# Producing the second copy of the split queries (`q_high`) by an on-chip DMA instead of a second ScalarE pass

A Trainium2 kernel in raw Bass, reviewed for correctness before it was run.

## The reference

~~~python
import numpy as np
import jax
import jax.numpy as jnp
def _softmax(x, axis=-1):
    return jax.nn.softmax(x, axis=axis)
def _gelu(x):
    return jax.nn.gelu(x, approximate=True)
def _silu(x):
    return jax.nn.silu(x)
def _sigmoid(x):
    return jax.nn.sigmoid(x)
def _layernorm(x, axis=-1, eps=1e-05):
    m = jnp.mean(x, axis=axis, keepdims=True)
    v = jnp.var(x, axis=axis, keepdims=True)
    return (x - m) / jnp.sqrt(v + eps)
def _scatter_add(tgt, idx, src, axis=0):
    return tgt.at[idx].add(src)
def _segment_sum(src, seg, n):
    return jax.ops.segment_sum(src, seg, n)
kernel_name = 'mk_xattn_seq_d1_seqx_r4_006ec0'
def setup_inputs(seed: int=0):
    np.random.seed(seed)
    _w = jnp.asarray
    def _rec_inputs():
        import jax
        import jax.numpy as jnp
        _rk = jax.random.key(seed)
        x = -0.0002928 + 1 * jax.random.normal(jax.random.fold_in(_rk, 1), (16, 256, 256), jnp.float32)
        _lenS = 256 - jax.random.randint(jax.random.fold_in(_rk, 7), (16,), 0, max(1, 256 // 4) + 1, jnp.int32)
        _lenS2 = 77 - jax.random.randint(jax.random.fold_in(_rk, 8), (16,), 0, max(1, 77 // 4) + 1, jnp.int32)
        _ctx_1024P = jax.random.normal(jax.random.fold_in(_rk, 11), (16, 16, 256), jnp.float32)
        _ctx_1024c = jax.random.dirichlet(jax.random.fold_in(_rk, 511), 0.3 * jnp.ones((16,), jnp.float32), (16, 77))
        _ctx_1024t = jnp.einsum('bsk,bkd->bsd', _ctx_1024c, _ctx_1024P)
        _ctx_1024t = _ctx_1024t * jax.lax.rsqrt(jnp.mean(jnp.square(_ctx_1024t)) + 1e-12) * 0.953939
        ctx_1024 = -1.39393e-06 + 0.999914 * (_ctx_1024t + 0.3 * jax.random.normal(jax.random.fold_in(_rk, 611), (16, 77, 256), jnp.float32))
        return (x, ctx_1024)
    x, ctx_1024 = _rec_inputs()
    def _L0_xattn_setup():
        import jax, jax.numpy as jnp
        import numpy as np
        D_MODEL = 256
        N_HEADS = 16
        D_K = D_MODEL // N_HEADS
        LN_EPS = 1e-05
        def _attention(query, key_value, W_qkv, b_qkv, W_o, b_o, ln_gamma, ln_beta):
            B, Sq, _ = query.shape
            Skv = key_value.shape[1]
            Wq, Wk, Wv = (W_qkv[:D_MODEL], W_qkv[D_MODEL:2 * D_MODEL], W_qkv[2 * D_MODEL:])
            bq, bk, bv = (b_qkv[:D_MODEL], b_qkv[D_MODEL:2 * D_MODEL], b_qkv[2 * D_MODEL:])
            Q = (query @ Wq.T + bq).reshape(B, Sq, N_HEADS, D_K).transpose(0, 2, 1, 3)
            K = (key_value @ Wk.T + bk).reshape(B, Skv, N_HEADS, D_K).transpose(0, 2, 1, 3)
            V = (key_value @ Wv.T + bv).reshape(B, Skv, N_HEADS, D_K).transpose(0, 2, 1, 3)
            scores = jnp.einsum('bhqd,bhkd->bhqk', Q.astype(jnp.float32), K.astype(jnp.float32))
            scores = scores / np.sqrt(D_K)
            attn = jax.nn.softmax(scores, axis=-1)
            context = jnp.einsum('bhqk,bhkd->bhqd', attn, V.astype(jnp.float32)).astype(query.dtype)
            context = context.transpose(0, 2, 1, 3).reshape(B, Sq, D_MODEL)
            output = context @ W_o.T + b_o
            x = output + query
            mu = jnp.mean(x, axis=-1, keepdims=True)
            var = jnp.mean(jnp.square(x - mu), axis=-1, keepdims=True)
            return (x - mu) / jnp.sqrt(var + LN_EPS) * ln_gamma + ln_beta
        key = jax.random.key(seed)
        ks = jax.random.split(key, 8)
        B, Sq, Skv = (2, 512, 512)
        scale = 1.0 / np.sqrt(D_MODEL)
        return {'query': jax.random.normal(ks[0], (B, Sq, D_MODEL), dtype=jnp.float32), 'key_value': jax.random.normal(ks[1], (B, Skv, D_MODEL), dtype=jnp.float32), 'W_qkv': jax.random.normal(ks[2], (3 * D_MODEL, D_MODEL), dtype=jnp.float32) * scale, 'b_qkv': jax.random.normal(ks[3], (3 * D_MODEL,), dtype=jnp.float32) * 0.01, 'W_o': jax.random.normal(ks[4], (D_MODEL, D_MODEL), dtype=jnp.float32) * scale, 'b_o': jax.random.normal(ks[5], (D_MODEL,), dtype=jnp.float32) * 0.01, 'ln_gamma': jnp.ones((D_MODEL,), dtype=jnp.float32), 'ln_beta': jnp.zeros((D_MODEL,), dtype=jnp.float32)}
    _L0_xattn_all = _L0_xattn_setup()
    _L0_xattn_in = {k: v for k, v in _L0_xattn_all.items() if k in ('W_qkv', 'b_qkv', 'W_o', 'b_o', 'ln_gamma', 'ln_beta')}
    del _L0_xattn_all
    return {'x': x, 'ctx_1024': ctx_1024, 'L0_xattn_W_qkv': _L0_xattn_in['W_qkv'], 'L0_xattn_b_qkv': _L0_xattn_in['b_qkv'], 'L0_xattn_W_o': _L0_xattn_in['W_o'], 'L0_xattn_b_o': _L0_xattn_in['b_o'], 'L0_xattn_ln_gamma': _L0_xattn_in['ln_gamma'], 'L0_xattn_ln_beta': _L0_xattn_in['ln_beta']}
def reference(x, ctx_1024, L0_xattn_W_qkv, L0_xattn_b_qkv, L0_xattn_W_o, L0_xattn_b_o, L0_xattn_ln_gamma, L0_xattn_ln_beta):
    import jax
    import jax.numpy as jnp
    def _L0_xattn_ref(query, key_value, W_qkv, b_qkv, W_o, b_o, ln_gamma, ln_beta):
        import jax, jax.numpy as jnp
        import numpy as np
        D_MODEL = 256
        N_HEADS = 16
        D_K = D_MODEL // N_HEADS
        LN_EPS = 1e-05
        def _attention(query, key_value, W_qkv, b_qkv, W_o, b_o, ln_gamma, ln_beta):
            B, Sq, _ = query.shape
            Skv = key_value.shape[1]
            Wq, Wk, Wv = (W_qkv[:D_MODEL], W_qkv[D_MODEL:2 * D_MODEL], W_qkv[2 * D_MODEL:])
            bq, bk, bv = (b_qkv[:D_MODEL], b_qkv[D_MODEL:2 * D_MODEL], b_qkv[2 * D_MODEL:])
            Q = (query @ Wq.T + bq).reshape(B, Sq, N_HEADS, D_K).transpose(0, 2, 1, 3)
            K = (key_value @ Wk.T + bk).reshape(B, Skv, N_HEADS, D_K).transpose(0, 2, 1, 3)
            V = (key_value @ Wv.T + bv).reshape(B, Skv, N_HEADS, D_K).transpose(0, 2, 1, 3)
            scores = jnp.einsum('bhqd,bhkd->bhqk', Q.astype(jnp.float32), K.astype(jnp.float32))
            scores = scores / np.sqrt(D_K)
            attn = jax.nn.softmax(scores, axis=-1)
            context = jnp.einsum('bhqk,bhkd->bhqd', attn, V.astype(jnp.float32)).astype(query.dtype)
            context = context.transpose(0, 2, 1, 3).reshape(B, Sq, D_MODEL)
            output = context @ W_o.T + b_o
            x = output + query
            mu = jnp.mean(x, axis=-1, keepdims=True)
            var = jnp.mean(jnp.square(x - mu), axis=-1, keepdims=True)
            return (x - mu) / jnp.sqrt(var + LN_EPS) * ln_gamma + ln_beta
        return _attention(query, key_value, W_qkv, b_qkv, W_o, b_o, ln_gamma, ln_beta)
    x = _L0_xattn_ref(x, ctx_1024, L0_xattn_W_qkv, L0_xattn_b_qkv, L0_xattn_W_o, L0_xattn_b_o, L0_xattn_ln_gamma, L0_xattn_ln_beta)
    return x
_drawn_inputs = setup_inputs
def setup_inputs(seed=0):
    import zlib
    import numpy as np
    out = dict(_drawn_inputs(seed))
    spreads = {'L0_xattn_ln_gamma': (1.0, 0.2), 'L0_xattn_ln_beta': (0.0, 0.1)}
    factors = {'L0_xattn_b_qkv': 6.543, 'L0_xattn_b_o': 6.257}
    for name, (base, spread) in spreads.items():
        noise = np.random.default_rng([zlib.crc32(name.encode()), seed]).standard_normal(out[name].shape)
        drawn = base * np.exp(spread * noise) if base else spread * noise
        out[name] = jnp.asarray(drawn.astype(out[name].dtype))
    for name, factor in factors.items():
        out[name] = (out[name] * factor).astype(out[name].dtype)
    return out
~~~

## The kernel before

This version passed the check below.

Parts that the change does not touch are left out, as marked.

~~~python
import math
from contextlib import ExitStack
import concourse.bass as bass
from concourse import mybir
F32 = mybir.dt.float32
F32R = mybir.dt.float32r
BF16 = mybir.dt.bfloat16
FP16 = mybir.dt.float16
U32 = mybir.dt.uint32
ALU = mybir.AluOpType
ACT = mybir.ActivationFunctionType
AX = mybir.AxisListType
B, SQ, D, SKV, H = 16, 256, 256, 77, 16
DK = D // H
P = 128
HALVES = 2
HH = H // HALVES
KC = D // P
QT = SQ // P
PAIR = 2 * SQ
PACKED = HH * SKV
TILES = -(-PACKED // P)
WIDE = TILES * P
UNITS = HALVES * TILES // 2
DMAX_HEADS = HH // 2
DMAX = QT * HALVES * 2
VW = DK + 1
VP = 3
GROUP = 4
GROUPS = B // GROUP
GK = GROUP * SKV
KSLOTS = 4
PSLOTS = 4
P32SLOTS = 2
MROWS = 32
LOW_TILES = 3
MIX_LOW = SKV * HH // 2 // P * P
MIX_HIGH = -(-SKV * HH // 2 // P) * P
LN_EPS = 1e-5
SCALE = 1.0 / math.sqrt(DK)
EXP_SHIFT = 10 * math.log(2.0)
LAST_STEP = B + 2
# ... lines 43 to 50 left out
SEGMENTS = segments()
NSEG = len(SEGMENTS)
class Step:
    def __init__(self, first):
# ... lines 55 to 63 left out
        self.load_k = s % 2 == 0 and 2 <= s <= B - 4
    def lin(self, a, c, by=1):
        return (a * self.first + c) // by
    def wait(self, eng, sem, a, c, by=1):
        if self.lin(a, c, by) > 0:
            eng.wait_ge(sem, self.lin(a, c, by))
    def batch(self, tensor, back, axis):
        return tensor[self.first - back] if axis == 0 else tensor[:, self.first - back]
# ... lines 72 to 74 left out
def cross_attention_kernel(nc, xT, x, cT, wqT, wkT, wvT, woT, bias_cols, bias_rows, ident,
                           minus_low, minus_high, out):
    ctx = ExitStack()
    with ctx:
        def sb(name, shape, dt, stack=ctx):
            return stack.enter_context(nc.sbuf_tensor(name, shape, dt))
        def sem(name):
            return ctx.enter_context(nc.semaphore(name))
# ... lines 83 to 89 left out
        xT_h, xT_l = sb("xT_h", [P, KC, PAIR], F32R), sb("xT_l", [P, KC, PAIR], F32R)
        q_low = [sb(f"q_low{n}", [P, HALVES, PAIR], F32R) for n in range(2)]
        q_high = [sb(f"q_high{n}", [P, HALVES, PAIR], F32R) for n in range(2)]
        q_lo = [sb(f"q_lo{n}", [P, HALVES, PAIR], F32R) for n in range(2)]
        ident_sb = sb("ident_sb", [P, P], F32)
        cols_sb = sb("cols_sb", [P, 3 * HALVES], F32)
        bq_sb, bk_sb, bv_sb = (cols_sb[:, HALVES * n:HALVES * (n + 1)] for n in range(3))
        rows_sb = sb("rows_sb", [P, 3 * D], F32)
        bo_sb, gamma_sb, beta_sb = (rows_sb[:, D * n:D * (n + 1)] for n in range(3))
        maxima = sb("maxima", [P, QT, MROWS], F32)
        shift, warm = sb("shift", [P, 1], F32), sb("warm", [P, 1], F32)
        recip = sb("recip", [P, HALVES, QT, HH], F32)
# ... lines 102 to 117 left out
        used = 4 * (HALVES * 2 * PAIR + 2 * QT * D + QT * D)
        sb("unused", [P, (2 * B * H * VP * VW - used) // 4], F32)
        p32 = sb("p32", [P, P32SLOTS, 2, SQ], F32)
        p_h, p_l = sb("p_h", [P, PSLOTS, 2, SQ], FP16), sb("p_l", [P, PSLOTS, 2, SQ], FP16)
        ctx_n = sb("ctx_n", [P, QT, D], F32)
        ctx_h, ctx_l = sb("ctx_h", [P, HALVES, SQ], F32R), sb("ctx_l", [P, HALVES, SQ], F32R)
        x_rows = sb("x_rows", [P, 2, QT, D], F32)
        q_mix.append(sb("q_mix1", [P, HALVES, 2, PAIR], F32R))
        def bank(name, shape):
            return ctx.enter_context(nc.psum_tensor(name, shape, F32))
        ps_s = [bank(f"ps_s{n}", [P, 2, SQ]) for n in range(2)]
        ps_acc = [bank(f"ps_acc{n}", [P, 512]) for n in range(2)]
        ps_d = [bank(f"ps_d{n}", [P, 512]) for n in range(2)]
        ps_x = [bank(f"ps_x{n}", [P, 512]) for n in range(2)]
        ld_w = [sem(f"ld_w{n}") for n in range(4)]
        ld_c = [sem(f"ld_c{n}") for n in range(2)]
        ld_cols, ld_rows, ld_ident, ld_minus = sem("ld_cols"), sem("ld_rows"), sem("ld_ident"), sem("ld_minus")
        ld_xT = sem("ld_xT")
        ld_k = [sem(f"ld_k{n}") for n in range(2)]
        ld_twin = [sem(f"ld_twin{n}") for n in range(2)]
        ld_mix = [sem(f"ld_mix{n}") for n in range(2)]
        ld_v = [sem(f"ld_v{n}") for n in range(2)]
        ld_x = [sem(f"ld_x{n}") for n in range(2)]
        st_out = [sem(f"st_out{n}") for n in range(2)]
        st_last = sem("st_last")
        cleared_k = [sem(f"cleared_k{n}") for n in range(2)]
        cleared_v, cleared_parts, cleared_m = sem("cleared_v"), sem("cleared_parts"), sem("cleared_m")
        minus_set, minus_copied, shift_set = sem("minus_set"), sem("minus_copied"), sem("shift_set")
        w_hi, w_lo = sem("w_hi"), sem("w_lo")
        c_hi, c_lo = sem("c_hi"), sem("c_lo")
        bo_done = sem("bo_done")
        pe_bo, pe_k, pe_v = sem("pe_bo"), sem("pe_k"), sem("pe_v")
        k_hi, k_lo = sem("k_hi"), sem("k_lo")
        v_hi, v_rest1, v_mid, v_low = sem("v_hi"), sem("v_rest1"), sem("v_mid"), sem("v_low")
        x_hi, x_lo = sem("x_hi"), sem("x_lo")
        pe_q, q_hi, q_lo_done = sem("pe_q"), sem("q_hi"), sem("q_lo_done")
        pe_d, max_done, pe_m, m_done = sem("pe_d"), sem("max_done"), sem("pe_m"), sem("m_done")
        pe_s, exp16, rest16 = sem("pe_s"), sem("exp16"), sem("rest16")
        pe_e, rec_done, norm_done = sem("pe_e"), sem("rec_done"), sem("norm_done")
        pe_t, ctx_hi, ctx_lo = sem("pe_t"), sem("ctx_hi"), sem("ctx_lo")
        pe_o, x_biased, y_done = sem("pe_o"), sem("x_biased"), sem("y_done")
        stats_done, var_done = sem("stats_done"), sem("var_done")
        half_set, eps_added, root_done = sem("half_set"), sem("eps_added"), sem("root_done")
        centred, scaled, result_done, finished = sem("centred"), sem("scaled"), sem("result_done"), sem("finished")
        block = ctx.enter_context(nc.Block())
        xT_v = xT.rearrange("(k p) q -> p k q", p=P)
        cT_v = cT.rearrange("(k p) q -> p k q", p=P)
        x_v = x.rearrange("(b t p) d -> b p t d", p=P, t=QT)
        out_v = out.rearrange("(b t p) d -> b p t d", p=P, t=QT)
        WK, WV, WQ, WO = range(4)
        split_w = {WK: (wk_h, wk_l), WV: (wv_h, wv_l), WQ: (wq_h, wq_l), WO: (wo_h, wo_l)}
        V_TASKS = B // 2
        def merged(t):
            return (t + 1) * P <= MIX_LOW or t * P >= MIX_HIGH
        def context_turned(s, f):
            return (ps_d[0], 0) if s == B and f else (ps_x[0], f * SQ)
        low_rows, high_rows = slice(P - MROWS, P), slice(0, MROWS)
        low_cols, high_cols = LOW_TILES * P, PACKED - LOW_TILES * P
        v_batch = HALVES * NSEG * VP * VW
# ... lines 177 to 180 left out
        def _(sp):
            def load_weight(n, w):
                sp.dma_start(w_raw[:, n], w.rearrange("(k p) n -> p k n", p=P)).then_inc(ld_w[n], 16)
            def load_k(batch, slot):
                for h in range(HH):
                    rows = slice(DK * h, DK * (h + 1))
                    sp.dma_start(
                        kblk[rows, 2 * slot:2 * slot + 2, :, :, SKV * h:SKV * (h + 1)].rearrange("p b f l k -> p (b f l) k").bitcast(F32),
                        kT[rows, bass.ds(batch, 2)].rearrange("p b f l k -> p (b f l) k").bitcast(F32)).then_inc(ld_k[slot], 16)
            def load_twins(batch, slot):
                for h in range(HH):
                    rows, twin = slice(DK * h, DK * (h + 1)), slice((DK * h + P // 2) % P, (DK * h + P // 2) % P + DK)
                    k0, k1 = SKV * h, SKV * (h + 1)
                    k0, k1 = (k0, min(k1, MIX_LOW)) if h < HH // 2 else (max(k0, MIX_HIGH), k1)
                    sp.dma_start(kblk[twin, 2 * slot:2 * slot + 2, :, 0, k0:k1].rearrange("p b f k -> p (b f) k").bitcast(F32),
                                 kT[rows, bass.ds(batch, 2), :, 0, k0 - SKV * h:k1 - SKV * h]
                                 .rearrange("p b f k -> p (b f) k").bitcast(F32),
                                 allow_slow_non_contiguous=k1 - k0 == 1).then_inc(ld_twin[slot], 16)
            def load_mix(slot):
                low, high = slice(0, P // 2), slice(P // 2, P)
                for part, to, source, rows in ((0, low, q_low, low), (0, high, q_lo, low),
                                               (1, low, q_lo, high), (1, high, q_high, high)):
                    sp.dma_start(q_mix[slot][to, :, part].bitcast(F32), source[slot][rows].bitcast(F32)).then_inc(ld_mix[slot], 16)
            def load_v(part):
                sp.wait_ge(cleared_v, (1, 3)[part])
                for done in (v_hi, v_mid, v_low):
                    sp.wait_ge(done, V_TASKS // 2 * (part + 1))
                b0, b1 = HALVES * B // 2 * part, HALVES * B // 2 * (part + 1)
                src = vparts[:].rearrange("p b (f h) v w -> p (b f) h (v w)", h=HH)
                dst = vblk.rearrange("p b f n v w -> p (b f) n (v w)")
                for t, h, row, key, n, seg in SEGMENTS:
                    sp.dma_start(dst[row:row + n, b0:b1, seg], src[key:key + n, b0:b1, h]).then_inc(ld_v[part], 16)
            load_weight(WK, wkT)
            load_weight(WV, wvT)
            load_weight(WQ, wqT)
            sp.dma_start(xT_raw[:], xT_v[:, :, 0:PAIR]).then_inc(ld_xT, 16)
            sp.dma_start(stage_low, minus_low).then_inc(ld_minus, 16)
            sp.dma_start(stage_high, minus_high).then_inc(ld_minus, 16)
            sp.dma_start(ident_sb[:], ident).then_inc(ld_ident, 16)
            load_weight(WO, woT)
            sp.dma_start(rows_sb[:], bias_rows.partition_broadcast(P)).then_inc(ld_rows, 16)
            sp.wait_ge(cleared_k[0], 1)
            sp.wait_ge(cleared_k[1], 1)
            sp.wait_ge(k_lo, HALVES)
            load_k(0, 0)
            sp.wait_ge(x_lo, 1)
            sp.dma_start(xT_raw[:], xT_v[:, :, PAIR:2 * PAIR]).then_inc(ld_xT, 16)
            sp.wait_ge(cleared_k[1], 2)
            sp.wait_ge(minus_set, 2)
            for slot in range(1, KSLOTS):
                for rows, c0, c1 in ((low_rows, 0, low_cols), (high_rows, low_cols, PACKED)):
                    sp.dma_start(kblk[rows, slot, :, 1, c0:c1].bitcast(F32),
                                 kblk[rows, 0, :, 1, c0:c1].bitcast(F32)).then_inc(minus_copied, 16)
            load_k(2, 1)
            load_v(0)
            def step(S):
                s = S.first
                if S.load_x:
                    S.wait(sp, x_lo, 1, 4, by=2)
                    sp.dma_start(xT_raw[:], xT_v[:, :, bass.ds(S.lin(SQ, 4 * SQ), PAIR)]).then_inc(ld_xT, 16)
                if S.load_k:
                    if s == 2:
                        sp.wait_ge(k_lo, HALVES * GROUPS)
                    S.wait(sp, pe_s, UNITS, 0)
                    load_k(S.lin(1, 2), (s // 2 + 1) % 2)
                    load_twins(S.lin(1, 2), (s // 2 + 1) % 2)
                if S.scores:
                    if s == 0:
                        sp.wait_ge(pe_v, V_TASKS)
                        sp.wait_ge(pe_bo, 1)
                    S.wait(sp, y_done, 1, -1)
                    sp.dma_start(x_rows[:, s % 2], S.batch(x_v, 0, 0)).then_inc(ld_x[s % 2], 16)
                if s == 0:
                    load_twins(2, 1)
                if s == 1:
                    load_v(1)
                if S.store:
                    if s < LAST_STEP:
                        S.wait(sp, result_done, 1, -2)
                        sp.dma_start(S.batch(out_v, 3, 0), result[:, (s - 3) % 2]).then_inc(st_out[(s - 3) % 2], 16)
                    else:
                        for t in range(QT):
                            sp.wait_ge(finished, t + 1)
                            sp.dma_start(out_v[B - 1][:, t], result[:, (B - 1) % 2, t]).then_inc(st_last, 16)
                if S.project_q:
                    S.wait(sp, q_lo_done, 1, 4)
                    if s == 2:
                        sp.wait_ge(ld_v[1], 16 * NSEG)
                    load_mix((s // 2 + 1) % 2)
            all_steps(step)
            sp.wait_ge(st_out[0], 16 * B // 2)
            sp.wait_ge(st_out[1], 16 * (B // 2 - 1))
            sp.wait_ge(st_last, 16 * QT)
        @block.tensor
        def _(pe):
            def mm(o, w, m, start, stop):
                return nc.tensor.matmul(o, w, m, start=start, stop=stop, skip_group_check=True)
            def three(o, w, m):
                for k in range(KC):
                    ins = chunk(o, w, m, k, k == 0)
                return ins
            def chunk(o, w, m, k, start):
                for a, b in ((0, 0), (0, 1), (1, 0)):
                    ins = mm(o, w(a, k), m(b, k), start and (a, b) == (0, 0), k == KC - 1 and (a, b) == (1, 0))
                return ins
            def project_k(g):
                if g:
                    pe.wait_ge(c_lo, g + 1)
                for f in range(HALVES):
                    if g == 0 and f == 0:
                        for i, (a, b) in enumerate(((0, 0), (1, 0), (0, 1))):
# ... lines 292 to 298 left out
                            for k in range(KC):
                                ins = mm(ps_x[0][:, 0:GK], (wk_h, wk_l)[a][:, k, 0:P], (c_h, c_l)[b][:, 0, k, :],
                                         (i, k) == (0, 0), (i, k) == (2, KC - 1))
                        ins.then_inc(pe_k, 1)
                        continue
                    if g == 2:
                        pe.wait_ge(q_lo_done, f + 1)
                    elif g:
                        pe.wait_ge(k_lo, HALVES * (g - 1) + f + 1)
                    three(ps_x[f][:, 0:GK], lambda a, k: (wk_h, wk_l)[a][:, k, f * P:(f + 1) * P],
                          lambda b, k: (c_h, c_l)[b][:, g % 2, k, :]).then_inc(pe_k, 1)
            def project_v(g, n):
# ... lines 311 to 318 left out
            def project_q(f):
                three(ps_x[f][:], lambda a, k: (wq_h, wq_l)[a][:, k, f * P:(f + 1) * P],
                      lambda b, k: (xT_h, xT_l)[b][:, k, :]).then_inc(pe_q, 1)
            project_k(0)
# ... lines 323 to 332 left out
            def step(S, between={}):
                s = S.first
                nb = s + 1
                def max_bank(j):
                    return ps_d[((DMAX + 1) * nb + j) % 2]
                def max_scores(j):
                    t, f, n = j // 4, j // 2 % 2, j % 2
                    rows = slice(n * P // 2, (n + 1) * P // 2)
                    if j == 0:
                        if nb % 2 == 0:
                            S.wait(pe, ld_k[nb // 2 % 2], 16 * HH, 16 * HH * (5 - nb % 4), by=4)
                            S.wait(pe, q_hi, 1, 3)
                        S.wait(pe, max_done, DMAX, DMAX)
                    elif j == 1:
                        S.wait(pe, m_done, 1, 1)
                    else:
                        S.wait(pe, max_done, DMAX, DMAX + j - 1)
                    q0 = nb % 2 * SQ + t * P
                    mm(max_bank(j)[:, 0:DMAX_HEADS * SKV], q_low[nb // 2 % 2][rows, f, q0:q0 + P],
                       kblk[rows, nb % KSLOTS, f, 0, n * DMAX_HEADS * SKV:(n + 1) * DMAX_HEADS * SKV],
                       True, True).then_inc(pe_d, 1)
                def turn_maxima():
                    S.wait(pe, max_done, DMAX, 2 * DMAX)
                    for t in range(QT):
                        ins = nc.tensor.transpose(max_bank(DMAX)[0:MROWS, t * P:(t + 1) * P], maxima[:, t, :], ident_sb[:])
                    ins.then_inc(pe_m, 1)
                def score_tile(u, n):
                    f, t = divmod(2 * u + n, TILES)
                    if n == 0:
                        S.wait(pe, exp16, UNITS, u - 1)
                        if s == 0 and u == 1:
                            pe.wait_ge(bo_done, 1)
                    if u == 0 and n == 0:
                        S.wait(pe, m_done, 1, 1)
                        S.wait(pe, q_lo_done, 1, 2 - s % 2)
                        if s == 0:
                            pe.wait_ge(minus_copied, 2 * (KSLOTS - 1) * 16)
                        elif s % 2 == 0:
                            S.wait(pe, ld_twin[s // 2 % 2], 16 * HH, 16 * HH * (s % 4), by=4)
                            S.wait(pe, ld_mix[s // 2 % 2], 16 * 4, 16 * 4 * (s % 4), by=4)
                    tile = slice(t * P, (t + 1) * P)
                    cols = slice(s % 2 * SQ, (s % 2 + 1) * SQ)
                    slot = s // 2 % 2
                    q = (q_low if t < LOW_TILES else q_high)[slot][:, f, cols]
                    o = ps_s[(UNITS * s + u) % 2][:, n, :]
                    if s >= 2 and merged(t):
                        mm(o, kblk[:, s % KSLOTS, f, 0, tile], q_mix[slot][:, f, t >= LOW_TILES, cols], True, False)
                    else:
                        mm(o, kblk[:, s % KSLOTS, f, 0, tile], q, True, False)
                        mm(o, kblk[:, s % KSLOTS, f, 0, tile], q_lo[slot][:, f, cols], False, False)
                    ins = mm(o, kblk[:, s % KSLOTS, f, 1, tile], q, False, True)
                    if n == 1:
                        ins.then_inc(pe_s, 1)
                def weigh(u, n, back):
                    g = 2 * u + n
                    f, t = divmod(g, TILES)
                    slot = (UNITS * (s - back) + u) % PSLOTS
                    heads = [x[1] for x in SEGMENTS if x[0] == t]
                    s0 = [x[5] for x in SEGMENTS if x[0] == t][0]
                    if n == 0:
                        S.wait(pe, rest16, UNITS, u + 1 - UNITS * back)
                    if t == 0:
# ... lines 395 to 401 left out
                    for qt in range(QT):
                        at = (qt * HH + heads[0]) * VW
                        o = ps_acc[f][:, at:at + len(heads) * VW].rearrange("p (n w) -> p n w", w=VW)
                        for j, (p, v) in enumerate(((p_h, 0), (p_h, 1), (p_h, 2), (p_l, 0), (p_l, 1))):
                            ins = mm(o, p[:, slot, n, qt * P:(qt + 1) * P],
                                     S.batch(vblk, back, 1)[:, f, s0:s0 + len(heads), v, :],
                                     t == 0 and qt == 0 and j == 0, t == TILES - 1 and qt == QT - 1 and j == 4)
                    if n == 1:
                        ins.then_inc(pe_e, 1)
                def turn_context(*halves):
                    S.wait(pe, norm_done, HALVES, halves[-1] - 1)
                    if S.project_q:
                        S.wait(pe, q_lo_done, 1, 3)
                    else:
                        S.wait(pe, ctx_lo, 1, -1)
# ... lines 417 to 422 left out
                def project_out(*halves):
                    S.wait(pe, ctx_lo, 1, halves[-1] if s == B else 0)
                    if S.project_q:
                        S.wait(pe, q_lo_done, 1, 4)
                    else:
                        S.wait(pe, y_done, 1, -1)
                    if s == 1:
                        pe.wait_ge(w_lo, 4)
                    for qt in range(QT):
                        for k in halves:
                            ins = chunk(ps_x[1][:, qt * D:(qt + 1) * D],
                                        lambda a, k: (ctx_h, ctx_l)[a][:, k, qt * P:(qt + 1) * P],
                                        lambda b, k: (wo_h, wo_l)[b][:, k, :], k,
# ... lines 436 to 438 left out
                def next_q(f):
                    if s == 0:
                        pe.wait_ge(k_lo, HALVES * (GROUPS - 1) + f + 1)
                    if f == 0:
                        S.wait(pe, x_lo, 1, 4, by=2)
                        S.wait(pe, ctx_lo, 1, -1)
                    else:
# ... lines 446 to 493 left out
        def _(act):
            copy, add = ACT.Copy, ACT.Identity
            weights = list(split_w.items())
            def load_context(g):
# ... lines 498 to 506 left out
                nc.scalar.activation(hi[:], w_raw[:, w], copy).then_inc(w_hi, 1)
            def context_hi(g):
                act.wait_ge(ld_c[g % 2], 16 * (g // 2 + 1))
                if g >= 2:
                    act.wait_ge(pe_v, 2 * (g - 1))
                nc.scalar.activation(c_h[:, g % 2], c_raw[:, g % 2], copy).then_inc(c_hi, 1)
            def key_hi(g):
                for f in range(HALVES):
                    act.wait_ge(pe_k, HALVES * g + f + 1)
                    nc.scalar.activation(kT[:, GROUP * g:GROUP * (g + 1), f, 0, :],
                                         ps_x[f][:, 0:GK].rearrange("p (b k) -> p b k", k=SKV), add,
                                         bias=bk_sb[:, f:f + 1]).then_inc(k_hi, 1)
            def value_part(v, part):
                return vparts[:, 2 * v:2 * v + 2, :, part, 0:DK].rearrange("p b h w -> p (b h) w")
            def value_hi(v):
                act.wait_ge(pe_v, v + 1)
                nc.scalar.activation(value_part(v, 0), ps_acc[v % 2][0:SKV, :].rearrange("p (n w) -> p n w", w=DK),
                                     copy).then_inc(v_hi, 1)
            def value_mid(v):
                act.wait_ge(v_rest1, v + 1)
                nc.scalar.activation(value_part(v, 1), vrest[:, v % 2].rearrange("p b (h w) -> p (b h) w", w=DK),
                                     copy).then_inc(v_mid, 1)
            def query_hi(f, slot):
                nc.scalar.activation(q_low[slot][:, f], ps_x[f][:], add, bias=bq_sb[:, f:f + 1])
                nc.scalar.activation(q_high[slot][:, f], ps_x[f][:], add, bias=bq_sb[:, f:f + 1]).then_inc(q_hi, 1)
            def split_x():
                nc.scalar.activation(xT_h[:], xT_raw[:], copy).then_inc(x_hi, 1)
            weight_hi(0)
            context_hi(0)
            weight_hi(1)
            act.wait_ge(ld_cols, 16)
            key_hi(0)
            context_hi(1)
            act.wait_ge(c_lo, 1)
            load_context(2)
            weight_hi(2)
            value_hi(0)
            act.wait_ge(ld_xT, 16)
            split_x()
            value_hi(1)
            key_hi(1)
            value_mid(0)
            value_mid(1)
            value_hi(2)
            context_hi(2)
            for f in range(HALVES):
                act.wait_ge(pe_q, f + 1)
                query_hi(f, 0)
            def step(S):
                s = S.first
                def exponentials(u):
                    S.wait(act, pe_s, UNITS, u + 1)
                    S.wait(act, rest16, UNITS, u + 1 - P32SLOTS)
                    S.wait(act, pe_e, UNITS, u + 1 - PSLOTS)
                    if s == 0 and u == 0:
                        act.wait_ge(pe_bo, 1)
                        act.wait_ge(w_lo, 4)
                    n = UNITS * s + u
                    nc.scalar.activation(p32[:, n % P32SLOTS], ps_s[n % 2][:], ACT.Exp, scale=SCALE)
                    nc.scalar.activation(p_h[:, n % PSLOTS], ps_s[n % 2][:], ACT.Exp, scale=SCALE).then_inc(exp16, 1)
                def context_hi_part(*halves):
                    f, n = halves[0], len(halves)
                    S.wait(act, pe_t, 1, f if s == B else 0)
                    S.wait(act, pe_o, 1, -1)
                    bank, at = context_turned(s, f)
                    nc.scalar.activation(ctx_h[:, f:f + n], bank[:, at:at + n * SQ].rearrange("p (f q) -> p f q", q=SQ),
                                         copy).then_inc(ctx_hi, 1)
                def write_maxima():
                    S.wait(act, pe_m, 1, 2)
                    if s == -1:
                        act.wait_ge(shift_set, 1)
                    nb = s + 1
                    cols = slice(nb % 2 * SQ, (nb % 2 + 1) * SQ)
                    m = ps_d[((DMAX + 1) * nb + DMAX) % 2][0:MROWS, 0:SQ].unsqueeze(1).broadcast_to([MROWS, HALVES, SQ])
                    nc.scalar.activation(q_low[nb // 2 % 2][low_rows, :, cols], m, add, bias=shift[low_rows, 0:1])
                    nc.scalar.activation(q_high[nb // 2 % 2][high_rows, :, cols], m, add,
                                         bias=shift[high_rows, 0:1]).then_inc(m_done, 1)
                for u in range(UNITS):
                    if u == 4 and S.maxima:
                        write_maxima()
                    if u == 3 and S.output and s < B and S.project_q:
                        context_hi_part(0, 1)
                    if S.scores:
                        exponentials(u)
                    if s == 0 and u < 2:
                        value_mid(V_TASKS - 2 + u)
                    if u < HALVES and S.project_q:
                        S.wait(act, pe_q, 1, 3 + u)
                        S.wait(act, pe_s, UNITS, 0)
                        query_hi(u, (s // 2 + 1) % 2)
                    if u == (2 if S.project_q else 1) and S.store and s < LAST_STEP:
                        S.wait(act, root_done, 1, -2)
                        S.wait(act, centred, QT, -2 * QT)
                        for t in range(QT):
                            r = result[:, (s - 3) % 2, t]
                            nc.scalar.activation(r, r, copy, scale=rs_y[:, (s - 3) % 2, t:t + 1]).then_inc(scaled, 1)
# ... lines 603 to 632 left out
        def _(dve):
            weights = list(split_w.items())
            v_ = nc.vector
            def lo(out_, whole, hi):
                return v_.tensor_tensor(out_, whole, hi.bitcast(F32), ALU.subtract)
            def lo_biased(out_, whole, bias, hi):
                return v_.scalar_tensor_tensor(out_, whole, bias, hi.bitcast(F32), ALU.add, ALU.subtract)
            v_.memset(shift[:], -EXP_SHIFT / SCALE).then_inc(shift_set, 1)
            v_.memset(kblk[:, 0].bitcast(F32), 0.0).then_inc(cleared_k[0], 1)
            v_.memset(maxima[:], 0.0).then_inc(cleared_m, 1)
            def weight_lo(n):
                w, (hi, low) = weights[n]
                dve.wait_ge(w_hi, n + 1)
                lo(low[:], w_raw[:, w], hi[:]).then_inc(w_lo, 1)
            def context_lo(g):
                dve.wait_ge(c_hi, g + 1)
                lo(c_l[:, g % 2], c_raw[:, g % 2], c_h[:, g % 2]).then_inc(c_lo, 1)
            def key_lo(g):
                for f in range(HALVES):
                    dve.wait_ge(k_hi, HALVES * g + f + 1)
                    part = kT[:, GROUP * g:GROUP * (g + 1), f]
                    lo_biased(part[:, :, 1, :], ps_x[f][:, 0:GK].rearrange("p (b k) -> p b k", k=SKV),
                              bk_sb[:, f:f + 1], part[:, :, 0, :]).then_inc(k_lo, 1)
            def value_part(v, part):
                return vparts[:, 2 * v:2 * v + 2, :, part, 0:DK].rearrange("p b h w -> p (b h) w")
            def value_rest(v):
                dve.wait_ge(v_hi, v + 1)
                if v >= 2:
                    dve.wait_ge(v_low, v - 1)
                v_.tensor_tensor(vrest[:, v % 2].rearrange("p b (h w) -> p (b h) w", w=DK),
                                 ps_acc[v % 2][0:SKV, :].rearrange("p (n w) -> p n w", w=DK),
                                 value_part(v, 0), ALU.subtract).then_inc(v_rest1, 1)
            def query_lo(f, slot):
                lo_biased(q_lo[slot][:, f], ps_x[f][:], bq_sb[:, f:f + 1], q_high[slot][:, f]).then_inc(q_lo_done, 1)
            def split_x():
                lo(xT_l[:], xT_raw[:], xT_h[:]).then_inc(x_lo, 1)
            def set_minus():
                dve.wait_ge(cleared_k[0], 1)
                dve.wait_ge(ld_minus, 32)
                v_.tensor_copy(kblk[low_rows, 0, :, 1, 0:low_cols], stage_low).then_inc(minus_set, 1)
                v_.tensor_copy(kblk[high_rows, 0, :, 1, low_cols:PACKED], stage_high).then_inc(minus_set, 1)
            weight_lo(0)
            context_lo(0)
            weight_lo(1)
            dve.wait_ge(ld_cols, 16)
            key_lo(0)
            context_lo(1)
            weight_lo(2)
            value_rest(0)
            dve.wait_ge(x_hi, 1)
            split_x()
            value_rest(1)
            key_lo(1)
            set_minus()
            value_rest(2)
            context_lo(2)
            for f in range(HALVES):
                dve.wait_ge(q_hi, f + 1)
                query_lo(f, 0)
            def step(S, between={}):
# ... lines 693 to 721 left out
                def bias_x():
                    slot = (s - 1) % 2
                    S.wait(dve, ld_x[slot], 8, 8 - 8 * slot)
                    v_.tensor_tensor(x_rows[:, slot], x_rows[:, slot], bo_sb.unsqueeze(1).broadcast_to([P, QT, D]),
                                     ALU.add).then_inc(x_biased, 1)
                def residual():
                    if s == 2:
# ... lines 729 to 731 left out
                    if not last:
                        S.wait(dve, centred, QT, -2 * QT)
                    v_.tensor_tensor(y_s.rearrange("p t d -> p (t d)"), ps_x[1][:],
                                     x_rows[:, s % 2].rearrange("p t d -> p (t d)"), ALU.add).then_inc(y_done, 1)
                def statistics(t):
                    v_.bn_stats(stats[:, t], y_s[:, t]).then_inc(stats_done, 1)
# ... lines 738 to 755 left out
                def queries(f):
                    S.wait(dve, q_hi, 1, 3 + f)
                    query_lo(f, (s // 2 + 1) % 2)
                def when(on, *what):
# ... lines 760 to 762 left out
                if last:
# ... lines 764 to 774 left out
                    for t in range(QT):
                        r = result[:, (B - 1) % 2, t]
                        v_.scalar_tensor_tensor(r, r, rs_y[:, (B - 1) % 2, t:t + 1], beta_sb, ALU.mult, ALU.add).then_inc(finished, 1)
                    return
                when(S.output, (denominators, 0))
# ... lines 780 to 807 left out
                if S.split_x:
                    S.wait(dve, x_hi, 1, 5, by=2)
                    split_x()
            def values(g):
                value_rest(2 * g)
                value_rest(2 * g + 1)
            def output_bias():
                dve.wait_ge(ld_rows, 16)
                dve.wait_ge(pe_bo, 1)
                v_.tensor_tensor(bo_sb, ps_s[1][:, 0, :], bo_sb, ALU.add).then_inc(bo_done, 1)
            def split_second_x():
                dve.wait_ge(x_hi, 2)
# ... lines 820 to 828 left out
        def _(pool):
# ... lines 830 to 853 left out
            def step(S):
                s = S.first
                for u in range(UNITS):
# ... lines 857 to 865 left out
                    if u == (2 if s < B - 1 else 4) and S.store and s < LAST_STEP:
                        r = result[:, (s - 3) % 2]
                        S.wait(pool, scaled, QT, -2 * QT)
                        g_.tensor_tensor(r, r, beta_sb.unsqueeze(1).broadcast_to([P, QT, D]),
                                         ALU.add).then_inc(result_done, 1)
                    if u == 3 and S.output and s != B - 1:
                        slot = (s - 1) % 2
                        xr = x_rows[:, slot]
                        S.wait(pool, ld_x[slot], 8, 8 - 8 * slot)
                        if s == 1:
                            pool.wait_ge(bo_done, 1)
                        g_.tensor_tensor(xr, xr, bo_sb.unsqueeze(1).broadcast_to([P, QT, D]), ALU.add).then_inc(x_biased, 1)
                if S.norm:
                    slot = s % 2
                    S.wait(pool, var_done, QT, -QT)
                    S.wait(pool, root_done, 1, -3)
                    g_.tensor_scalar(rs_v[:, slot], meanvar_all[:, int(s == B + 1), :, 1], LN_EPS, 1.0,
                                     ALU.add, ALU.mult).then_inc(eps_added, 1)
                    S.wait(pool, eps_added, 1, -1)
                    S.wait(pool, scaled, QT, -3 * QT)
                    if s == 2:
                        pool.wait_ge(half_set, 1)
                    g_.tensor_tensor(rs_y[:, slot], rs_v[:, slot], minus_half[:], ALU.pow).then_inc(root_done, 1)
            all_steps(step)
def kernel(x, ctx_1024, L0_xattn_W_qkv, L0_xattn_b_qkv, L0_xattn_W_o, L0_xattn_b_o, L0_xattn_ln_gamma,
# ... lines 891 to 896 left out
    xr = np.asarray(x).reshape(B * SQ, D)
    minus = np.zeros((MROWS, HALVES, PACKED), np.float32)
    for f in range(HALVES):
        for h in range(HH):
# ... lines 901 to 911 left out
    ins = [nc.dram_tensor(f"in_{k}", list(a.shape), F32, kind="ExternalInput").ap() for k, a in arrays.items()]
    out = nc.dram_tensor("out_dram", [B * SQ, D], F32, kind="ExternalOutput").ap()
# ... lines 914 to 917 left out
~~~

## The change

The change takes work off ScalarE. In the steady loop `query_hi` now evacuates the projected queries from PSUM once, into `q_low`, and the sync queue copies rows 32 to 127 of that tile into `q_high` with the new `load_high`. Rows 0 to 31 of `q_high` are left to `write_maxima`, which fills them anyway. New semaphores `ld_high` hold back the score matmuls and the overwrite of `q_low` by the maxima, and `query_lo` now subtracts `q_low`.

~~~diff
--- before.py
+++ after.py
@@ -137,8 +137,9 @@
         ld_twin = [sem(f"ld_twin{n}") for n in range(2)]
         ld_mix = [sem(f"ld_mix{n}") for n in range(2)]
         ld_v = [sem(f"ld_v{n}") for n in range(2)]
         ld_x = [sem(f"ld_x{n}") for n in range(2)]
+        ld_high = [sem(f"ld_high{n}") for n in range(2)]
         st_out = [sem(f"st_out{n}") for n in range(2)]
         st_last = sem("st_last")
         cleared_k = [sem(f"cleared_k{n}") for n in range(2)]
         cleared_v, cleared_parts, cleared_m = sem("cleared_v"), sem("cleared_parts"), sem("cleared_m")
@@ -200,8 +201,11 @@
                 low, high = slice(0, P // 2), slice(P // 2, P)
                 for part, to, source, rows in ((0, low, q_low, low), (0, high, q_lo, low),
                                                (1, low, q_lo, high), (1, high, q_high, high)):
                     sp.dma_start(q_mix[slot][to, :, part].bitcast(F32), source[slot][rows].bitcast(F32)).then_inc(ld_mix[slot], 16)
+            def load_high(slot):
+                rows = slice(MROWS, P)
+                sp.dma_start(q_high[slot][rows].bitcast(F32), q_low[slot][rows].bitcast(F32)).then_inc(ld_high[slot], 16)
             def load_v(part):
                 sp.wait_ge(cleared_v, (1, 3)[part])
                 for done in (v_hi, v_mid, v_low):
                     sp.wait_ge(done, V_TASKS // 2 * (part + 1))
@@ -262,8 +266,10 @@
                         for t in range(QT):
                             sp.wait_ge(finished, t + 1)
                             sp.dma_start(out_v[B - 1][:, t], result[:, (B - 1) % 2, t]).then_inc(st_last, 16)
                 if S.project_q:
+                    S.wait(sp, q_hi, 1, 4)
+                    load_high((s // 2 + 1) % 2)
                     S.wait(sp, q_lo_done, 1, 4)
                     if s == 2:
                         sp.wait_ge(ld_v[1], 16 * NSEG)
                     load_mix((s // 2 + 1) % 2)
@@ -367,8 +373,9 @@
                         S.wait(pe, q_lo_done, 1, 2 - s % 2)
                         if s == 0:
                             pe.wait_ge(minus_copied, 2 * (KSLOTS - 1) * 16)
                         elif s % 2 == 0:
+                            S.wait(pe, ld_high[s // 2 % 2], 16, 16 * (s % 4), by=4)
                             S.wait(pe, ld_twin[s // 2 % 2], 16 * HH, 16 * HH * (s % 4), by=4)
                             S.wait(pe, ld_mix[s // 2 % 2], 16 * 4, 16 * 4 * (s % 4), by=4)
                     tile = slice(t * P, (t + 1) * P)
                     cols = slice(s % 2 * SQ, (s % 2 + 1) * SQ)
@@ -526,10 +533,9 @@
                 act.wait_ge(v_rest1, v + 1)
                 nc.scalar.activation(value_part(v, 1), vrest[:, v % 2].rearrange("p b (h w) -> p (b h) w", w=DK),
                                      copy).then_inc(v_mid, 1)
             def query_hi(f, slot):
-                nc.scalar.activation(q_low[slot][:, f], ps_x[f][:], add, bias=bq_sb[:, f:f + 1])
-                nc.scalar.activation(q_high[slot][:, f], ps_x[f][:], add, bias=bq_sb[:, f:f + 1]).then_inc(q_hi, 1)
+                nc.scalar.activation(q_low[slot][:, f], ps_x[f][:], add, bias=bq_sb[:, f:f + 1]).then_inc(q_hi, 1)
             def split_x():
                 nc.scalar.activation(xT_h[:], xT_raw[:], copy).then_inc(x_hi, 1)
             weight_hi(0)
             context_hi(0)
@@ -550,8 +556,9 @@
             value_hi(2)
             context_hi(2)
             for f in range(HALVES):
                 act.wait_ge(pe_q, f + 1)
+                nc.scalar.activation(q_high[0][:, f], ps_x[f][:], add, bias=bq_sb[:, f:f + 1])
                 query_hi(f, 0)
             def step(S):
                 s = S.first
                 def exponentials(u):
@@ -575,8 +582,10 @@
                     S.wait(act, pe_m, 1, 2)
                     if s == -1:
                         act.wait_ge(shift_set, 1)
                     nb = s + 1
+                    if nb % 2 == 0:
+                        S.wait(act, ld_high[nb // 2 % 2], 16, 16 + 16 * (nb % 4), by=4)
                     cols = slice(nb % 2 * SQ, (nb % 2 + 1) * SQ)
                     m = ps_d[((DMAX + 1) * nb + DMAX) % 2][0:MROWS, 0:SQ].unsqueeze(1).broadcast_to([MROWS, HALVES, SQ])
                     nc.scalar.activation(q_low[nb // 2 % 2][low_rows, :, cols], m, add, bias=shift[low_rows, 0:1])
                     nc.scalar.activation(q_high[nb // 2 % 2][high_rows, :, cols], m, add,
@@ -662,9 +671,9 @@
                 v_.tensor_tensor(vrest[:, v % 2].rearrange("p b (h w) -> p (b h) w", w=DK),
                                  ps_acc[v % 2][0:SKV, :].rearrange("p (n w) -> p n w", w=DK),
                                  value_part(v, 0), ALU.subtract).then_inc(v_rest1, 1)
             def query_lo(f, slot):
-                lo_biased(q_lo[slot][:, f], ps_x[f][:], bq_sb[:, f:f + 1], q_high[slot][:, f]).then_inc(q_lo_done, 1)
+                lo_biased(q_lo[slot][:, f], ps_x[f][:], bq_sb[:, f:f + 1], q_low[slot][:, f]).then_inc(q_lo_done, 1)
             def split_x():
                 lo(xT_l[:], xT_raw[:], xT_h[:]).then_inc(x_lo, 1)
             def set_minus():
                 dve.wait_ge(cleared_k[0], 1)
~~~

## The check

The check is the build for the chip, then a run in the instruction-level simulator with its race detector on. The run must end, and the outputs must be finite and agree with the reference within bounds. The ways it can end:

A. it passes
B. a data race: two accesses to the same memory (SBUF, PSUM or DRAM) that nothing orders, a PSUM bank conflict among them
C. a semaphore race: a wait that different increments can meet, or an increment or clear that is not ordered with a wait and can change what the wait sees
D. deadlock or hang: instructions wait on each other for ever, whether the build finds the cycle, the simulator stops, or the run times out
E. NaN or inf turns up in an output or on the way
F. wrong values: finite, but they differ from the reference by more than the check allows
G. a read of memory that was never written or still holds another tile's data, or an access out of bounds
H. the build refuses the kernel: no space, an operand or instruction that the hardware rules do not allow, or a check of the builder such as low-precision accumulation
I. the chip stops the program with an error

## The review, before the run

**Schedule.** `project_q` steps are taken as s = 0, 2, …, 12, which fits `q_lo_done` and `q_hi` rising from 2 by two each. Step s fills slot `(s // 2 + 1) % 2` for batches s+2 and s+3.

**`ld_high` counts.** Slot 1 is loaded at s = 0, 4, 8, 12 and slot 0 at s = 2, 6, 10.
- TensorE waits for (16s + 16(s%4))/4. That is 16 at s=2 (slot 1), 16 at s=4 (slot 0), 32 at s=6 and 64 at s=14, so each matches the loads issued.
- ScalarE's wait in `write_maxima` gives the same values with nb for s, and no wait at nb=0, where slot 0 comes from the prologue.
- Only one load per slot is in flight, so no increment can stand in for another.

**`q_low` into `load_high`.** `S.wait(sp, q_hi, 1, 4)` asks for s+4, which covers both halves. Rows 96 to 127 are overwritten later by `write_maxima`, which now waits for `ld_high` when nb is even. The odd nb follows on the same engine. Safe.

**`q_high` reused.** `load_high` overwrites the previous pair's tile. `q_hi` follows ScalarE's `S.wait(act, pe_s, UNITS, 0)`, so the old score matmuls are finished. TensorE had itself waited for the old `ld_mix`, so the old mix reads are finished too. Safe.

**`query_lo` reading `q_low`.** It must precede the maxima overwrite. The old code had the same hazard on `q_high[0:32]`, and the path through `max_done` and `pe_m` is unchanged. Safe.

**Rows 0 to 31 of `q_high`.** `load_high` writes 32 to 127 and `write_maxima` writes 0 to 31. They are disjoint and together cover all that the score matmuls read. `load_mix` does not read rows 0 to 31 of `q_high`.

**Deadlock.** In step s the sync queue reaches `load_high` after `y_done` (s-1) and `result_done` (s-2). Those depend on ScalarE work up to u=2 of the same step. ScalarE needs the load only at u=4 of step s+1, so no cycle appears.

**The other reader of `q_high`: `load_mix`.** This place deserves the least trust. Its fourth transfer is `(1, high, q_high, high)`, which reads `q_high[slot]` rows 64 to 127. Those rows used to be written by ScalarE, and `q_lo_done` covered them because `query_lo` read `q_high` after `q_hi`.

Now `load_high` writes rows 32 to 127 by DMA, just before on the same queue. Between the two stand only `S.wait(sp, q_lo_done, 1, 4)` and, at s=2, `ld_v[1]`. `q_lo_done` comes from VectorE, which waits on `q_hi` and reads `q_low`. It says nothing about the DMA having landed. No `sp.wait_ge` on `ld_high` exists anywhere; only TensorE and ScalarE wait on it, both later.

The Trainium skill's DMA page (Bandwidth & Descriptors) says that two DMAs on one queue or engine are not ordered for a read after a write, and that the issuer must wait for the first one's full semaphore. Queue order therefore does not close this.

In time the overlap is real. `load_high` moves 96 partitions of 4 KiB, about 393 KB: roughly 0.9 µs of data plus about 2 µs fixed cost. The last `query_lo` handles 512 fp32 elements per partition, roughly 0.6 to 0.7 µs, and then the four mix transfers go out together. At s=0 slot 1 of `q_high` has never been written, so the read could meet unwritten bytes. At later steps it could meet the queries of two pairs earlier. With the race detector on, the unordered pair should be reported first.

**Rest.** The F32R bitcasts follow the existing pattern, there are only two new semaphores, and the DMA keeps the partition in dim 0. The numerics are the same, since `q_high` is a bit copy of `q_low`.

Chances: A 0.10, B 0.80, C 0.02, D 0.01, E 0.01, F 0.02, G 0.03, H 0.01, I 0.00.

Forecast: B

## The result

The version failed with a data race.

~~~text
RaceCondition: Single-core race (core 0)
READ(q_high1) without proper synchronization with prior op WRITE(q_high1) that updates ld_high1 to 16, but this READ only waited on ld_high1 >= 0. Both are SDMA packets (numbered per (queue, engine) ring, over the whole run, in the order their producers registered them): prior is packets on HWDGE queue of SP (qSPDynamicHW) engines 0,1,2,3,4,5,6,7,8,9,10,11,12,13,14,15 (#54 on engine 0); current is packets on HWDGE queue of SP (qSPDynamicHW) engines 0,1,2,3,4,5,6,7,8,9,10,11,12,13,14,15 (#58 on engine 0): the two DMAs spray these bytes over their engines differently (or the simulator does not k [cut]
Prior Instruction I-120 :  SP DMACopy wait:S[q_hi]>=4 out=[dt.float32@q_high1_set+32768:[[1024, 96], [1, 1024]]] in=[dt.float32@q_low1_set+32768:[[1024, 96], [1, 1024]]] queue=qSPDynamicHW mode=Copy oob_is_err=True cce_op=AluOpType.bypass single_packet=False ant_dge_precooked=False  update:S[ld_high1]+=16
Current Instruction I-125 :  SP DMACopy out=[dt.float32@q_mix1_set+131584:[[2048, 64], [1024, 2], [1, 512]]] in=[dt.float32@q_high1_set+65536:[[1024, 64], [512, 2], [1, 512]]] queue=qSPDynamicHW mode=Copy oob_is_err=True cce_op=AluOpType.bypass single_packet=False ant_dge_precooked=False  update:S[ld_mix1]+=16
~~~

## The repair

A later version passed the same check. Against the failing version:

~~~diff
--- before.py
+++ after.py
@@ -194,19 +194,19 @@
                     k0, k1 = SKV * h, SKV * (h + 1)
                     k0, k1 = (k0, min(k1, MIX_LOW)) if h < HH // 2 else (max(k0, MIX_HIGH), k1)
                     sp.dma_start(kblk[twin, 2 * slot:2 * slot + 2, :, 0, k0:k1].rearrange("p b f k -> p (b f) k").bitcast(F32),
                                  kT[rows, bass.ds(batch, 2), :, 0, k0 - SKV * h:k1 - SKV * h]
                                  .rearrange("p b f k -> p (b f) k").bitcast(F32),
                                  allow_slow_non_contiguous=k1 - k0 == 1).then_inc(ld_twin[slot], 16)
             def load_mix(slot):
                 low, high = slice(0, P // 2), slice(P // 2, P)
                 for part, to, source, rows in ((0, low, q_low, low), (0, high, q_lo, low),
-                                               (1, low, q_lo, high), (1, high, q_high, high)):
+                                               (1, low, q_lo, high), (1, high, q_low, high)):
                     sp.dma_start(q_mix[slot][to, :, part].bitcast(F32), source[slot][rows].bitcast(F32)).then_inc(ld_mix[slot], 16)
             def load_high(slot):
                 rows = slice(MROWS, P)
                 sp.dma_start(q_high[slot][rows].bitcast(F32), q_low[slot][rows].bitcast(F32)).then_inc(ld_high[slot], 16)
             def load_v(part):
                 sp.wait_ge(cleared_v, (1, 3)[part])
                 for done in (v_hi, v_mid, v_low):
                     sp.wait_ge(done, V_TASKS // 2 * (part + 1))
                 b0, b1 = HALVES * B // 2 * part, HALVES * B // 2 * (part + 1)
@@ -579,18 +579,19 @@
                     nc.scalar.activation(ctx_h[:, f:f + n], bank[:, at:at + n * SQ].rearrange("p (f q) -> p f q", q=SQ),
                                          copy).then_inc(ctx_hi, 1)
                 def write_maxima():
                     S.wait(act, pe_m, 1, 2)
                     if s == -1:
                         act.wait_ge(shift_set, 1)
                     nb = s + 1
                     if nb % 2 == 0:
                         S.wait(act, ld_high[nb // 2 % 2], 16, 16 + 16 * (nb % 4), by=4)
+                        S.wait(act, ld_mix[nb // 2 % 2], 16 * 4, 16 * 4 + 16 * 4 * (nb % 4), by=4)
                     cols = slice(nb % 2 * SQ, (nb % 2 + 1) * SQ)
                     m = ps_d[((DMAX + 1) * nb + DMAX) % 2][0:MROWS, 0:SQ].unsqueeze(1).broadcast_to([MROWS, HALVES, SQ])
                     nc.scalar.activation(q_low[nb // 2 % 2][low_rows, :, cols], m, add, bias=shift[low_rows, 0:1])
                     nc.scalar.activation(q_high[nb // 2 % 2][high_rows, :, cols], m, add,
                                          bias=shift[high_rows, 0:1]).then_inc(m_done, 1)
                 for u in range(UNITS):
                     if u == 4 and S.maxima:
                         write_maxima()
                     if u == 3 and S.output and s < B and S.project_q:
~~~

## Which parts matter

Each of these was run through the same check:

- only the part of the repair at lines 203 to 203 (from `(1, low, q_lo, high), (1, high, q_high, high)):`) of the failing version: failed with a data race ("RaceCondition: Single-core race (core 0) / WRITE(q_low1) without proper synchronization with prior op READ(q_low1) that updates ld_mix1 to 64, but this WRITE only waited on ld_mix1 >= 0. The prior op is SDMA packets on HWDGE queue of SP (qSPDynamicHW) engines 0,1,2,3,4,5,6,7,8,9,10,11,12,13,14,15 (#58 on engine 0). / Prior Instruction I-125 :  SP DMACopy out=[dt.float32@q_mix1_set+131584:[[2048, 64], [1024, 2], [1, 512]]] in=[dt.float32@q_low1_set+65536:[[1024, 64], [512, 2], [1, 512]]] queue=qSPDynamicHW mode=Copy oob_is_err=True cce_op=AluOpType.bypass")
- only the part of the repair at lines 588 to 588 (from `cols = slice(nb % 2 * SQ, (nb % 2 + 1) * SQ)`) of the failing version: failed with a data race, as before

## Why

**The fault.** `load_high` writes `q_high[slot]` rows 32 to 127 by DMA, and `load_mix` reads rows 64 to 127 of it just after, on the same queue. The read is the last entry of its list, `(1, high, q_high, high)`. Between the two calls stands `S.wait(sp, q_lo_done, 1, 4)`, and at s=2 also the wait on `ld_v[1]`.

Neither wait covers the new DMA. `q_lo_done` comes from `query_lo` on VectorE, which follows `q_hi` and now reads `q_low`. Before the change that chain was enough: ScalarE wrote `q_high`, `q_hi` followed, `query_lo` read `q_high`, and `q_lo_done` rose. The change moved the writer to a DMA whose only completion signal is `ld_high`, and the sync queue never waits on `ld_high`. Only TensorE and ScalarE do, both later.

**The message, counted out.** At s=0, `S.wait(sp, q_hi, 1, 4)` asks for 4 and the slot is `(0 // 2 + 1) % 2` = 1. That is `wait:S[q_hi]>=4` on `q_high1`. A row holds 2 × 512 = 1024 elements, so offset 32768 is row 32 with 96 rows: `load_high`. Offset 65536 of the reader is row 64 with 64 rows. Its output offset 131584 is 64 × 2048 + 512, the high half of part 1 of `q_mix`: the fourth transfer of `load_mix`. Packet numbers #54 and #58 agree with one `load_high` followed by four mix transfers. The write takes `ld_high1` to 16, and the read "only waited on ld_high1 >= 0".

**The repair.** This repair needs both of its edits: the runs of parts show that each fails alone.

- The edit in `load_mix` reads `q_low` instead of `q_high` for rows 64 to 127. `q_low` is written by ScalarE, and the sync queue has already waited for `q_hi`. `load_high` only copies those bits, so the values are the same. This removes the read that raced.
- That edit alone creates another conflict. `write_maxima` overwrites `q_low` rows 96 to 127 (`low_rows`), which the mix transfer now reads. Run alone, it failed with a race of a `q_low1` write against the read that updates `ld_mix1` to 64. Before, the mix read only rows 0 to 63 of `q_low`, so no such wait was needed.
- The edit in `write_maxima` waits for `ld_mix`. Its value is 16 × (nb + nb % 4): 64 at nb=2 (slot 1) and nb=4 (slot 0), 128 at nb=6, 256 at nb=14. This matches 64 per load of a slot, with no wait at nb=0. Odd nb follows on the same engine. Run alone, it leaves the original race as it was.

Together they cure the fault and do not merely silence the check: every read of the mix now has an ordered writer, and the overwrite waits for the reads. The repair leaves the counts of `ld_high`, `query_lo` and the TensorE waits as they were.

An alternative is a wait of the sync queue on `ld_high[slot]` between the two calls. It would keep `q_high` as the source, but it is not run.

The run stopped at the first race, so the evidence does not show whether the simulated values would have been wrong, nor the same pair on slot 0.

## On a chip

Yes, it could do harm: the fourth mix transfer could copy bytes of `q_high` that `load_high` has not yet landed, so `q_mix` would hold an earlier pair's queries or, on the first use of the slot, whatever was there. This rests on the Trainium skill's page "DMA: Bandwidth & Descriptors", which says a DMA that reads what an earlier one writes can see stale data even on the same engine and queue. How often it would hit in this kernel is not run.

## The review in hindsight

The review named the letter, the buffer and the very transfer. The deciding step was to look for readers of `q_high` other than the score matmuls. It found `(1, high, q_high, high)` and asked what signalled the new writer's completion. It then noted that `q_lo_done` "says nothing about the DMA having landed".

It also refused to take queue order for data order. That mattered, because both DMAs sit on the sync queue in program order, and the tool confirms that this does not order them.

The checks it closed as safe (the `ld_high` counts, `q_low` into `load_high`, the reuse of `q_high`) agree with the repaired version, which keeps those lines and passes. No real flaw shows. The estimate of overlap times was not needed for the verdict and no run tests it.

## What to carry to other kernels

When a buffer's writer moves from a compute engine to a DMA, list every reader of the buffer and check that each is ordered after the DMA's completion, for instance by a wait on the DMA's own semaphore, itself or through an engine that did. A wait that used to cover the write through another engine's progress no longer does unless that engine waits for the DMA. Two DMAs on one queue are not ordered write before read; a wait of the issuer for the full increment of the first, itself or through an engine that did, orders them. When the cure redirects a read to another tensor, check who overwrites that tensor next: here the new source had rows that a later write reused, and it needed a second wait.
